# A change to a kernel

A Trainium2 kernel in raw Bass. Each change is traced through the code before it is run; then its result is given, and at the end why.

## The inputs

The reference program's inputs, by name, type and shape:

~~~text
x: float32 [4, 512, 512]
fside_BxSxS_0: float32 [4, 512, 512]
cond_512: float32 [4, 128]
L0_cond_w: float32 [512]
L0_cond_u: float32 [512]
L0_attn_Wq: float32 [512, 512]
L0_attn_Wk: float32 [512, 512]
L0_attn_Wv: float32 [512, 512]
L0_attn_Wg: float32 [512, 512]
L0_attn_Wo: float32 [512, 512]
L0_attn_gamma: float32 [512]
L0_attn_beta: float32 [512]
L0_cond2_w: float32 [512]
L0_cond2_u: float32 [512]
L0_ffn_gate_weight: float32 [16, 512]
L0_ffn_e_score_correction_bias: float32 [16]
L0_ffn_gate_proj: float32 [16, 352, 512]
L0_ffn_up_proj: float32 [16, 352, 512]
L0_ffn_down_proj: float32 [16, 512, 352]
L0_ffn_shared_gate_w: float32 [704, 512]
L0_ffn_shared_up_w: float32 [704, 512]
L0_ffn_shared_down_w: float32 [512, 704]
L1_cond_w: float32 [512]
L1_cond_u: float32 [512]
L1_attn_W_in: float32 [2192, 512]
L1_attn_W_theta: float32 [32, 512]
L1_attn_W_lambda: float32 [16, 512]
L1_attn_W_out: float32 [512, 1024]
L1_attn_B_bias: float32 [1, 64]
L1_attn_C_bias: float32 [1, 64]
L1_attn_A_log: float32 [16]
L1_attn_D_param: float32 [16]
L1_attn_dt_bias: float32 [16]
L1_cond2_w: float32 [512]
L1_cond2_u: float32 [512]
L1_ffn_gate_w: float32 [2048, 512]
L1_ffn_up_w: float32 [2048, 512]
L1_ffn_down_w: float32 [512, 2048]
~~~

## The kernel

This version passes the check below. Parts that the changes do not touch are left out, as marked.

~~~python
from contextlib import ExitStack
import concourse.bass as bass
from concourse import mybir
import numpy as np
F32 = mybir.dt.float32
F32R = mybir.dt.float32r
BF16 = mybir.dt.bfloat16
U32 = mybir.dt.uint32
ALU = mybir.AluOpType
ACT = mybir.ActivationFunctionType
AX = mybir.AxisListType
P = 128
NB, T, D = 4, 512, 512
NC = D // P
NT = T // P
LAYERS = 4
GH, GK = 16, 32
HPC = P // GK
NL, NLM = 7, 4
NE, EI, NSH = 16, 352, 2
ST = -(-NSH * EI // P)
MT = ST + NE * EI // P
GUW, DW = 2 * NC * P, D
TOPK = 6
SLOTS = 256
NTL = (NB * T * TOPK + NE * (SLOTS - 1)) // SLOTS
CAP = NB * T
EC = -(-EI // P)
SH, SP_, SN = 16, 64, 64
DI = SH * SP_
FI = 2048
FB = FI // 512
QB = 32
MAGIC = 12582912.0
E4M3_LOW = 1.5 * 2.0 ** 14
TWO_PI = (6.28125, float(np.float32(2 * np.pi - 6.28125)),
          2 * np.pi - 6.28125 - float(np.float32(2 * np.pi - 6.28125)))
class Event:
    def __init__(self, sem, per, unit=1, before=0):
        self.sem, self.per, self.unit, self.before = sem, per, unit, before
    def at(self, b, k):
        return (b * self.per + k + self.before) * self.unit
def constant_table():
# ... lines 44 to 66 left out
    parts["low16"] = np.tile(np.tril(np.ones((NE, NE)), -1).reshape(1, -1), (P, 1))
    parts["low4"] = np.tile(np.tril(np.ones((4, 4)), -1).reshape(1, -1), (P, 1))
    expert = np.arange(NE)
    parts["ebase"] = np.tile(expert * CAP - 1.0, (P, 1))
    parts["eidx"] = np.tile(expert, (P, 1))
    parts["cidx"] = np.tile(np.arange(TOPK), (P, 1))
    parts["jidx"] = np.tile(np.arange(NTL), (P, 1))
    parts["tokid"] = np.arange(NB * NT) * P + np.arange(P)[:, None]
    parts["eps"] = np.tile(np.array([[1e-5, 1.1920929e-07, 1.0, 0.0]]), (P, 1))
# ... lines 76 to 80 left out
def value_selectors():
    selv = np.zeros((P, GK, HPC, GK), np.float32)
    for h in range(HPC):
        for v in range(GK):
            selv[h * GK + v, v, h, :] = 1.0
    return selv.reshape(P, -1)
def expert_rows():
    sel = np.zeros((3, NE, NE * EI), np.float32)
    for e in range(NE):
        sel[:, e, e * EI:(e + 1) * EI] = 1.0
    return sel.reshape(3 * NE, -1)
def build(nc, A, out, scratch_fq, scratch_mx):
    cat, ctab = constant_table()
    U = mybir.dt.uint32
    d_wo = nc.dram_tensor("scratch_wo", [P, NC * D], F32, kind="Internal").ap()
    d_gb = nc.dram_tensor("scratch_gb", [P, 2 * NC], F32, kind="Internal").ap()
    d_x = nc.dram_tensor("scratch_x", [NB, P, NC, T], F32, kind="Internal").ap()
    d_h = nc.dram_tensor("scratch_h", [NB * T, D], F32, kind="Internal").ap()
    d_r = nc.dram_tensor("scratch_r", [NB, 2, P, NC, T], F32, kind="Internal").ap()
    d_gu = nc.dram_tensor("scratch_gu", [NE, P, 2 * NC, EI], F32, kind="Internal").ap()
    d_ids = nc.dram_tensor("scratch_ids", [NE * CAP, 1], U, kind="Internal").ap()
    d_y = nc.dram_tensor("scratch_y", [NTL * SLOTS, D], F32, kind="Internal").ap()
    ctx = ExitStack()
    with ctx:
        def sb(name, cols, parts=P):
            return ctx.enter_context(nc.sbuf_tensor("sb_" + name, [parts, cols], F32))
        def ev(name, per, unit=1, before=0):
            return Event(ctx.enter_context(nc.semaphore(name)), per, unit, before)
        def series(name, steps, once=False):
            sem = ctx.enter_context(nc.semaphore(name))
            return [Event(sem, 0 if once else steps, 1, i) for i in range(steps)]
        banks = [ctx.enter_context(nc.psum_tensor(f"bank{i}", [P, 512], F32)) for i in range(8)]
        def bank(i, rows=P):
            return banks[i][0:rows, :]
        passed = ctx.enter_context(nc.semaphore("passed"))
        def hold(eng):
            eng.sem_inc(passed, 1)
        const = sb("const", ctab.shape[1])
        def cst(name, rows=P):
            a, n = cat[name]
            return const[0:rows, a:a + n]
# ... lines 122 to 124 left out
        R = [sb(f"ratio{i}", NC * T) for i in range(LAYERS)]
        small = sb("small", 1024)
        pos = [0]
        def carve(n, parts=P):
            pos[0] += n
            return small[0:parts, pos[0] - n:pos[0]]
# ... lines 131 to 158 left out
        NTK = NT * TOPK
# ... lines 160 to 165 left out
        WCOLS = 17408
        work = sb("work", WCOLS)
        def w(a, n, parts=P):
            assert a + n <= WCOLS, (a, n)
            return work[0:parts, a:a + n]
        RCOLS = 12288
# ... lines 172 to 183 left out
        NPAIR = N1 + NB * NC
# ... lines 185 to 208 left out
        NU = NB * NC
# ... lines 210 to 258 left out
        NYG = 6
# ... lines 260 to 310 left out
        def ch(ap, c):
            return ap[:, c * T:(c + 1) * T]
        def r3(ap, n):
            return ap.rearrange("p (a n) -> p a n", n=n)
        def tile_of(x, k):
            return x[:, 0:NC * T].rearrange("p (c t) -> p c t", c=NC)[:, :, k * P:(k + 1) * P]
# ... lines 317 to 328 left out
        PIECES = (3, 1, 0, 2)
        OB = (1, 2, 3, 7)
# ... lines 331 to 354 left out
        NIN, NQV = 4, 3
        PQ = 2048
# ... lines 357 to 362 left out
        NFQ, NMX = 26, 48
        NPREP = NFQ + NMX
# ... lines 365 to 413 left out
        def unit_of(m):
            if m < N1:
                return m // NC // 2, m // NC % 2, m % NC
            return (m - N1) // NC, 2, m % NC
        LAST = NTL - 3
        def ratio_steps(j):
            a, b = (NB * NC * 6 * min(i, LAST) // LAST for i in (j, j + 1))
            return range(a, b)
        def prep_tiles(j):
            a, b = (NPREP * min(max(i, 0), LAST) // LAST for i in (j, j + 1))
            return range(a, b)
        block = ctx.enter_context(nc.Block())
        @block.sync
        def _(sp):
# ... lines 428 to 438 left out
            def load_piece(c, i):
                m = PIECES[i]
                sp.dma_start(gw[:, m, :, :], A["w_qkvg"][c][:, m, :, :]).then_inc(ld_gw.sem, 16)
            def load_f(m):
                b, _, c = unit_of(m)
                if m >= 2:
                    sp.wait_ge(r_done.sem, r_done.at(m - 2, 1))
                sp.dma_start(fch[m % 2], A["fT"][b][c]).then_inc(ld_f[m % 2].sem, 16)
            def lay_out(e):
                n = 0
                while n < EI:
                    t, at = divmod(ST * P + e * EI + n, P)
                    k = min(P - at, EI - n)
                    src = A["moe_w"][t][:, 0:GUW].rearrange("p (a o) -> p a o", o=P)[:, :, at:at + k]
                    sp.dma_start(d_gu[e][:, :, n:n + k], src).then_inc(relaid.sem, 16)
                    n += k
            pieces = sum((ST * P + (e + 1) * EI - 1) // P - (ST * P + e * EI) // P + 1 for e in range(NE))
            load_f(0)
            load_f(1)
            sp.dma_start(r3(X1[0], T), A["xT"][0]).then_inc(ld_x.sem, 16)
            for i in range(4):
# ... lines 460 to 465 left out
            for m in range(2, 6):
                load_f(m)
            def store_r(m):
                b, _, c = unit_of(m)
                sp.wait_ge(r_done.sem, r_done.at(m, 1))
                for g in range(2):
                    sp.dma_start(d_r[b, g][:, c, :], ch(R[g], c)).then_inc(st_r[m % 2].sem, 16)
            def load_prep(i):
                if i >= NIN:
                    sp.wait_ge(prep_q.sem, i - NIN + 1)
                sp.dma_start(pin[i % NIN], A["w_fq"][i] if i < NFQ else A["w_mx"][i - NFQ])\
                  .then_inc(prep_ld[i % NIN].sem, 16)
            def store_prep(i):
                s = i % 2
                sp.wait_ge(prep_c.sem, i + 1)
                if i < NFQ:
                    dst = scratch_fq[i // 4][:, :, (i % 4) * P:(i % 4 + 1) * P]
                else:
                    k = i - NFQ
                    dst = scratch_mx[k // 12][(k // 4) % 3][:, :, (k % 4) * P:(k % 4 + 1) * P]
                sp.dma_start(dst, r3(pt_[s], P)).then_inc(prep_st[s].sem, 16)
            rows = d_ids.rearrange("(q p s) o -> q p (s o)", p=P, s=2)
            moe_rows = A["moe_w"].rearrange("t p n -> (t p) n")
            experts = {}
            def load_gate_up(j):
                e = sp.value_load(tile_tab[0][0:1, j:j + 1], min_val=0, max_val=NE - 1)
                q = sp.value_load(tile_tab[1][0:1, j:j + 1], min_val=0, max_val=NE * CAP // SLOTS - 1)
                experts[j] = e
                sp.dma_start(idx[j % 4], rows[bass.DynSlice(q, 1)].rearrange("a p s -> (a p) s"))\
                  .then_inc(ld_ix[j % 4].sem, 16)
                sp.dma_start(egu[j % 3][:, :, 0:EI], d_gu[bass.DynSlice(e, 1)].rearrange("a p n o -> (a p) n o"))\
                  .then_inc(ld_eg[j % 3].sem, 16)
            def load_down(j):
                e = experts.pop(j)
                a = e * EI + ST * P
                d3 = r3(edn[j % 3], D)
                sp.dma_start(d3[:, 0:2, :], moe_rows[bass.DynSlice(a, 2 * P), GUW:GUW + DW]
                             .rearrange("(m p) n -> p m n", p=P)).then_inc(ld_ed[j % 3].sem, 16)
                sp.dma_start(d3[0:EI - 2 * P, 2, :], moe_rows[bass.DynSlice(a + 2 * P, EI - 2 * P), GUW:GUW + DW])\
                  .then_inc(ld_ed[j % 3].sem, 16)
            def first_tiles():
                sp.wait_ge(e_tab.sem, e_tab.at(0, 1))
                for i in range(2):
                    sp.wait_ge(ids_put[i].sem, ids_put[i].at(1, NTK))
                sp.wait_ge(relaid.sem, 16 * pieces)
                for j in range(2):
                    sp.wait_ge(e_pad[j].sem, e_pad[j].at(0, 1))
                    load_gate_up(j)
                    load_down(j)
            for b in range(NB):
                if b + 1 < NB:
                    if b:
                        sp.wait_ge(st_x1.sem, st_x1.at(b - 1, 1))
                    sp.dma_start(r3(X1[(b + 1) % 2], T), A["xT"][b + 1]).then_inc(ld_x.sem, 16)
                for c in range(1, NC + 1):
                    u = b * NC + c
                    for i in range(4):
                        sp.wait_ge(g_proj.sem, g_proj.at(u - 1, i + 1))
                        if u < NU:
                            load_piece(c % NC, i)
                    lay_out(b * NC + c - 1)
                    load_f(2 * NC * b + NC + c + 1)
                for t in range(NT):
                    sp.wait_ge(m_hrow.sem, m_hrow.at(b, t + 1))
                    sp.dma_start(d_h[b * T + t * P:b * T + (t + 1) * P, :], hrow[t % 2])\
                      .then_inc(st_h[t % 2].sem, 16)
                if b == NB - 1:
                    first_tiles()
                else:
                    for c in range(NC):
                        load_f(2 * NC * (b + 1) + c + 2)
                sp.wait_ge(x1b.sem, x1b.at(b, NC))
                sp.dma_start(d_x[b], r3(X1[b % 2], T)).then_inc(st_x1.sem, 16)
            for i in range(NIN):
                load_prep(i)
            sp.wait_ge(e_pad[2].sem, e_pad[2].at(0, 1))
            load_gate_up(2)
            load_down(2)
            for j in range(NTL):
                for r in ratio_steps(j - 1) if j else ():
                    if r % 6 == 5:
                        m = N1 + r // 6
                        store_r(m)
                        if m + 2 < NPAIR:
                            load_f(m + 2)
                for i in prep_tiles(j - 1):
                    if i + NIN < NPREP:
                        load_prep(i + NIN)
                for i in prep_tiles(j - 2):
                    store_prep(i)
                if j + 3 < NTL:
                    sp.wait_ge(e_up.sem, e_up.at(j, 2))
                    load_gate_up(j + 3)
                if 1 <= j < NTL - 2:
                    sp.wait_ge(e_down.sem, e_down.at(j - 1, 2))
                    load_down(j + 2)
                for jj in ([j - 1] if j else []) + ([j] if j == NTL - 1 else []):
                    sp.wait_ge(e_y.sem, e_y.at(jj, 2))
                    sp.dma_start(d_y[jj * SLOTS:(jj + 1) * SLOTS, :].rearrange("(p s) d -> p (s d)", s=2), yo[jj % 2])\
                      .then_inc(st_y[jj % 2].sem, 16)
            for i in range(2):
                sp.wait_ge(prep_st[i].sem, 16 * (NPREP // 2))
                sp.wait_ge(st_r[i].sem, 32 * (NB * NC // 2))
            def load_batch(b):
                sp.dma_start(r3(xb[:, :], T), d_x[b]).then_inc(ld_xb.sem, 16)
                sp.dma_start(r3(R[2][:, :], T), d_r[b, 0]).then_inc(ld_r2.sem, 16)
            def load_r3(b):
                sp.dma_start(r3(R[3][:, :], T), d_r[b, 1]).then_inc(ld_r3.sem, 16)
            sp.wait_ge(st_x1.sem, st_x1.at(NB - 1, 1))
# ... lines 575 to 577 left out
            for b in range(NB):
                for m in (2, 0, 1, 3):
                    if b and m == 2:
                        sp.wait_ge(f_down.sem, f_down.at(b - 1, FB - 1))
                    if b and m == 3:
                        sp.wait_ge(f_down.sem, f_down.at(b - 1, FB))
                    sp.dma_start(wzx[:, m, :, :], scratch_fq[m]).then_inc(ld_sw.sem, 16)
# ... lines 585 to 590 left out
                for ib in range(FB):
# ... lines 592 to 598 left out
                    sp.dma_start(fw[s], scratch_mx[ib].rearrange("m p c o -> p m c o")).then_inc(ld_fw[s].sem, 16)
                    if ib == 1 and b + 1 < NB:
                        load_batch(b + 1)
                        sp.dma_start(wm6, scratch_fq[6][:, :, 0:256]).then_inc(ld_sm.sem, 16)
# ... lines 603 to 606 left out
        def _(pe):
# ... lines 608 to 610 left out
            def project(u, i):
                c, m = u % NC, PIECES[i]
                if c and i == 0:
                    pe.wait_ge(ld_gw.sem, ld_gw.at(u, 4))
                if c and i >= 2:
                    pe.wait_ge(g_evac.sem, g_evac.at(u, i - 1))
                elif c > 1:
# ... lines 618 to 646 left out
            def key_transposes(u):
                pe.wait_ge(g_upd.sem, g_upd.at(u, NL))
                pe.wait_ge(g_dv.sem, g_dv.at(u, 1))
                for k in range(NT - 1):
                    mm = pe.transpose(bank(7)[:, k * P:(k + 1) * P], kS[u % 2][:, k * P:(k + 1) * P], idn)
                mm.then_inc(g_kt.sem, 1)
            def states(u):
                pe.wait_ge(g_ktm.sem, g_ktm.at(u, 1))
                for k in range(NT - 1):
                    mm = pe.matmul(bank(7)[:, k * P:(k + 1) * P], ktm[:, k * P:(k + 1) * P],
                                   Vt[u % 2][:, k * P:(k + 1) * P], start=True, stop=True)
                mm.then_inc(g_kv.sem, 1)
            def same_step(u):
                pe.wait_ge(g_pool.sem, g_pool.at(u, 2))
                if u % NC:
                    pe.wait_ge(g_sbd.sem, g_sbd.at(u - 1, 1))
                for k in range(NT):
                    mm = pe.matmul(bank(7)[:, 384 + k * HPC:384 + (k + 1) * HPC], qk[:, k * P:(k + 1) * P],
                                   cst("own_head")[:, ::GK], start=True, stop=True)
                mm.then_inc(g_d.sem, 1)
            def values(u, blocks):
                if 0 in blocks:
                    pe.wait_ge(g_rect.sem, g_rect.at(u, NL - NLM))
                    pe.wait_ge(g_mrg.sem, g_mrg.at(u, NLM))
                    if u:
                        pe.wait_ge(y_evac.sem, y_evac.at(u - 1, 1))
                for k in blocks:
                    for h in range(HPC):
                        a = k * P + h * GK
                        pe.matmul(bank(6)[h * GK:(h + 1) * GK, k * P:(k + 1) * P], Vt[u % 2][:, a:a + GK],
                                  Am[u % 2][:, (k * HPC + h) * P:(k * HPC + h + 1) * P], start=(k == 0), stop=False)
            def values_end(u):
                for k in range(NT):
                    pe.matmul(bank(6)[:, k * P:(k + 1) * P], dv[:, k * P:(k + 1) * P], idn, start=False, stop=False)
                pe.wait_ge(g_sbd.sem, g_sbd.at(u, 1))
                for k in range(NT - 1):
                    mm = pe.matmul(bank(6)[:, (k + 1) * P:(k + 2) * P], Sbd[:, k * P:(k + 1) * P],
                                   qc[:, k * P:(k + 1) * P], start=False, stop=(k == NT - 2))
                mm.then_inc(g_y.sem, 1)
            def chunk(b, c):
                u = b * NC + c
                for i in range(NL):
                    scores(u, i)
                    if i == 0 and c:
                        key_transposes(u - 1)
                    if i == 1 and c:
                        states(u - 1)
                    if i < 3 and c < NC - 1:
                        project(u + 1, i)
                    if i == 3:
                        same_step(u)
                    if i in (3, 4) and c:
                        values(u - 1, range(2 * i - 6, 2 * i - 4))
                    if i == 4 and c:
                        values_end(u - 1)
                    if i == 5 and c < NC - 1:
                        project(u + 1, 3)
                    if b == 0 and c == NC - 1 and i < NC:
                        if i == 0:
                            pe.wait_ge(ld_wo.sem, 32)
# ... lines 707 to 750 left out
                def shared_down(j):
                    pe.wait_ge(m_prod.sem, m_prod.at(b, j + 1))
                    for oc in range(NC):
                        mm = pe.matmul(bank(oc), shw[j][:, GUW + oc * P:GUW + (oc + 1) * P], inter[j % 2],
                                       start=(j == 0), stop=(j == ST - 1))
                    mm.then_inc(m_down.sem, 1)
# ... lines 757 to 791 left out
            GA, GB, UC, YB, XB, QB_ = 4, 5, 6, (0, 1), (2, 3), 7
            def expert_x(j):
                pe.wait_ge(e_rows[j % 2].sem, 32 * (j // 2 + 1))
                for s in range(2):
                    if j:
                        pe.wait_ge(e_xt.sem, e_xt.at(j - 1, s + 1))
                    for c in range(NC):
                        mm = pe.transpose(bank(XB[s])[:, c * P:(c + 1) * P], hg[j % 2][:, s, c * P:(c + 1) * P], idn)
                    mm.then_inc(e_x.sem, 1)
            def expert_in(j, which, m, dst):
                for k in range(NC):
                    mm = pe.matmul(dst, egu[j % 3][:, which * NC + k, m * P:(m + 1) * P], xt[j % 2][:, k, :],
                                   start=(k == 0), stop=(k == NC - 1))
                return mm
            def expert_down(j):
                pe.wait_ge(e_int.sem, j + 1)
                pe.wait_ge(ld_ed[j % 3].sem, 32 * (j // 3 + 1))
                for s in range(2):
                    if j:
                        pe.wait_ge(e_y.sem, e_y.at(j - 1, s + 1))
                    for m in range(EC):
                        mm = pe.matmul(bank(YB[s]), einter[j % 2][:, m * SLOTS + s * P:m * SLOTS + (s + 1) * P],
                                       edn[j % 3][:, m * D:(m + 1) * D], start=(m == 0), stop=(m == EC - 1))
                    mm.then_inc(e_down.sem, 1)
            def prep_transpose(i):
                pe.wait_ge(prep_q.sem, i + 1)
                if i:
                    pe.wait_ge(prep_c.sem, i)
                for c in range(4):
                    mm = pe.transpose(bank(QB_)[:, c * P:(c + 1) * P], pq[i % 2][:, c * P:(c + 1) * P], idn)
                mm.then_inc(prep_t.sem, 1)
# ... lines 823 to 847 left out
            def combine(b, k):
                pe.wait_ge(y_sum.sem, y_sum.at(b, k + 1))
                if k:
                    pe.wait_ge(x2_ready.sem, x2_ready.at(b, k))
                for c in range(NC):
                    mm = pe.transpose(bank(7)[:, c * P:(c + 1) * P], yacc[k % 2][:, c * P:(c + 1) * P], idn)
                mm.then_inc(y_tr.sem, 1)
# ... lines 855 to 857 left out
            for b in range(NB):
# ... lines 859 to 908 left out
                def cs_bcast(k, g):
                    for hh in range(4):
                        h = g * 4 + hh
                        mm = pe.matmul(bank(5 + g % 2)[:, hh * P:(hh + 1) * P], idn[0:SH, h:h + 1].to_broadcast([SH, P]),
                                       cst_[:, k * P:(k + 1) * P], start=True, stop=True)
                    mm.then_inc(s_csb.sem, 1)
                def diagonal(k, g):
                    pe.wait_ge(s_m.sem, s_m.at(b, k * 4 + g + 1))
                    for hh in range(4):
                        h = g * 4 + hh
                        mm = pe.matmul(bank(h // 8)[:, (h % 8) * SP_:(h % 8 + 1) * SP_],
                                       Md[:, g % 2, hh * P:(hh + 1) * P],
                                       Xg[k % 2][:, h * SP_:(h + 1) * SP_], start=True, stop=True)
                    mm.then_inc((s_yd if g == 3 else s_mu).sem, 1)
                def y_transposes(k):
                    pe.wait_ge(s_yn.sem, s_yn.at(b, k + 1))
                    for i in range(8):
                        mm = pe.transpose(bank(2 + i // 4)[:, (i % 4) * P:(i % 4 + 1) * P],
                                          Yt[k % 2][:, i * P:(i + 1) * P], idn)
                    mm.then_inc(s_tr.sem, 1)
# ... lines 929 to 988 left out
                def x_transpose(t):
                    pe.wait_ge(h_tile.sem, h_tile.at(b, t + 1))
                    if t:
                        pe.wait_ge(f_vx.sem, f_vx.at(b, t))
                    for c in range(NC):
                        mm = pe.transpose(bank(7)[:, c * P:(c + 1) * P], ch(hT, c)[:, t * P:(t + 1) * P], idn)
                    mm.then_inc(f_tx.sem, 1)
                def xq_transpose(t):
                    pe.wait_ge(f_qx.sem, f_qx.at(b, t + 1))
                    if t == 1:
                        pe.wait_ge(f_xT.sem, f_xT.at(b, 1))
                    elif t > 1:
                        pe.wait_ge(f_hT.sem, f_hT.at(b, t - 1))
                    for c in range(NC):
                        mm = pe.transpose(bank(6)[:, c * P:(c + 1) * P], fqx[t % 2][:, c * P:(c + 1) * P], idn)
                    mm.then_inc(f_tq.sem, 1)
# ... lines 1005 to 1008 left out
                def f_transposes(i):
                    pe.wait_ge(f_q.sem, f_q.at(b, i + 1))
                    if i < NT - 1:
                        pe.wait_ge(f_xT.sem, f_xT.at(b, i + 2))
                    else:
                        pe.wait_ge(f_hT.sem, f_hT.at(b, i))
                    for c in range(4):
                        mm = pe.transpose(bank(6)[:, c * P:(c + 1) * P], fq[i % 2][:, c * P:(c + 1) * P], idn)
                    mm.then_inc(f_tr.sem, 1)
                def f_downs(ib):
                    pe.wait_ge(f_hT.sem, f_hT.at(b, (ib + 1) * NT))
                    for oc in range(NC):
                        for i in range(4):
                            mm = pe.matmul(bank(oc), fw[ib % 2][:, 2, i, oc * P:(oc + 1) * P], hqT[ib % 2][:, i, :],
                                           start=(ib == 0 and i == 0), stop=(ib == FB - 1 and i == 3))
                    mm.then_inc(f_down.sem, 1)
                for ib in range(FB):
                    pe.wait_ge(ld_fw[ib % 2].sem, ld_fw[ib % 2].at(b, ib // 2 + 1))
                    for t in range(NT):
# ... lines 1028 to 1046 left out
                        if i + 2 < NT:
                            x_transpose(i + 2)
                        if b + 1 < NB and i >= 7 and i % 2 and i < 15:
                            combine(b + 1, (i - 7) // 2)
                        if t == 1 and ib:
                            f_downs(ib - 1)
                f_transposes(FB * NT - 1)
                f_downs(FB - 1)
        def ratio_exps(act, m, second):
            if second:
                act.wait_ge(r_min2.sem, r_min2.at(m, 1))
                act.activation(eup[:, T:2 * T], fmin_u, ACT.Exp).then_inc(r_exp2.sem, 1)
            else:
                act.wait_ge(r_min.sem, r_min.at(m, 1))
                act.activation(ekp[:, T:2 * T], fmin_e, ACT.Exp)
                act.activation(eup[:, T:2 * T], fmin_u, ACT.Exp).then_inc(r_exp.sem, 1)
        @block.scalar
        def _(act):
# ... lines 1065 to 1071 left out
            def sigmoids0(b):
                act.wait_ge(ld_x.sem, 16 * (b + 1))
                if b:
                    act.wait_ge(g_proj.sem, g_proj.at(b * NC - 1, 4))
                for c in range(NC):
                    act.activation(ch(hT, c), ch(X1[b % 2], c), ACT.Sigmoid).then_inc(sig0.sem, 1)
            def exps(m):
                act.wait_ge(r_min.sem, r_min.at(m, 1))
                act.activation(ekp[:, T:2 * T], fmin_e, ACT.Exp)
                act.activation(eup[:, T:2 * T], fmin_u, ACT.Exp).then_inc(r_exp.sem, 2)
            exps(0)
            sigmoids0(0)
            for m in range(1, NC + 1):
                exps(m)
            def evacuate(u, i):
                c, m = u % NC, PIECES[i]
                act.wait_ge(g_proj.sem, g_proj.at(u, i + 1))
                if m == 0 and u >= 2:
                    act.wait_ge(g_pool.sem, g_pool.at(u - 2, 2))
                src = bank(i % 2 if c else PB0[m])
                dst = (qS, kS, Vt, aS)[m][u % 2]
                if m == 3:
                    q = act.activation(dst, src, ACT.Sigmoid)
                elif m == 0:
                    q = act.activation(dst, src, ACT.Copy, scale=float(GK) ** -0.5)
                else:
                    q = act.activation(dst, src, ACT.Copy)
                q.then_inc(g_evac.sem, 1)
            def spread(u):
                act.wait_ge(g_pool.sem, g_pool.at(u, 1))
                for h in range(HPC):
                    r = slice(h * GK, (h + 1) * GK)
                    q = act.activation(qe[u % 2][r, h * T:(h + 1) * T], qa[r, :], ACT.Copy)
                q.then_inc(g_qe.sem, 1)
            def rectangles(u, i):
                act.wait_ge(g_s.sem, g_s.at(u, i + 1))
                if i == NLM:
                    act.wait_ge(g_mrg.sem, g_mrg.at(u, NLM))
                size, first = 1 << i, 2 + (u * NL + i) % 2 * 2
                dst = Am[u % 2].rearrange("p (g n a l) -> p g n a l", g=16, a=2, l=size)
                for half in range(2):
                    src = bank(first + half).rearrange("p (g n l) -> p g n l", g=8, l=size)
                    for n in range(P // 2 // size):
                        r = slice(2 * size * n, 2 * size * n + size)
                        q = act.activation(dst[r, 8 * half:8 * half + 8, n, 1, :], src[r, :, n, :], ACT.Copy)
                q.then_inc(g_rect.sem, 1)
            def carry_over(u):
                act.wait_ge(g_upd.sem, g_upd.at(u, NL))
                for h in range(HPC):
                    r = slice(h * GK, (h + 1) * GK)
                    act.activation(qc[r, :], qe[u % 2][r, h * T + P:(h + 1) * T], ACT.Copy)
                act.wait_ge(g_kt.sem, g_kt.at(u, 1))
                act.activation(ktm, bank(7)[:, 0:3 * P], ACT.Copy).then_inc(g_ktm.sem, 1)
            def y_out(u):
                act.wait_ge(g_y.sem, g_y.at(u, 1))
                act.activation(ch(yT, u % NC), bank(6), ACT.Copy).then_inc(y_evac.sem, 1)
            for b in range(NB):
                for i in range(4):
                    evacuate(b * NC, i)
                spread(b * NC)
                for c in range(NC):
                    u = b * NC + c
                    if c:
                        carry_over(u - 1)
                    if c + 1 < NC:
                        for i in range(3):
                            evacuate(u + 1, i)
                    elif b == 0:
                        act.wait_ge(wo_beta.sem, wo_beta.at(0, 1))
                        act.activation(wob, bank(1)[:, 0:NC], ACT.Copy)
                        for k in range(NC):
                            q = act.activation(wo[:, k, :], wo[:, k, :], ACT.Copy, scale=gb[:, k:k + 1])
                        q.then_inc(wo_scaled.sem, 1)
                    rectangles(u, 4)
                    if c:
                        y_out(u - 1)
                    if c + 1 < NC:
                        spread(u + 1)
                    rectangles(u, 5)
                    if c + 1 < NC:
                        evacuate(u + 1, 3)
                    if u + 1 < NU:
                        exps(2 * NC * b + NC + c + 1)
                    rectangles(u, 6)
                carry_over(b * NC + NC - 1)
                y_out(b * NC + NC - 1)
                for c in range(NC):
                    act.wait_ge(ln_cent.sem, ln_cent.at(b, c + 1))
                    act.activation(ch(ysq, c), ch(yT, c), ACT.Square).then_inc(ln_sq.sem, 1)
                act.wait_ge(ln_var.sem, ln_var.at(b, 1))
                act.activation(sdv, bank(6), ACT.Sqrt, bias=eps_ln).then_inc(ln_sd.sem, 1)
                for c in range(NC):
                    act.wait_ge(x1a.sem, x1a.at(b, c + 1))
                    act.activation(ch(h1, c), ch(X1[b % 2], c), ACT.Sigmoid).then_inc(sig1.sem, 1)
                act.wait_ge(m_logit.sem, m_logit.at(b, 1))
                act.activation(comb, bank(7)[:, 0:NT * NE], ACT.Sigmoid).then_inc(m_score.sem, 1)
                for t in range(NT):
                    act.wait_ge(m_ht.sem, m_ht.at(b, t + 1))
                    if b or t >= 2:
                        act.wait_ge(st_h[t % 2].sem, st_h[t % 2].at(b, t // 2))
                    act.activation(hrow[t % 2], bank(4 + t % 2), ACT.Copy).then_inc(m_hrow.sem, 1)
                if b + 1 < NB:
                    sigmoids0(b + 1)
                for j in range(ST):
                    act.wait_ge(m_gate.sem, m_gate.at(b, j + 1))
                    if j >= 2:
                        act.wait_ge(m_prod.sem, m_prod.at(b, j - 1))
                    act.activation(sgt[j % 2], bank(4), ACT.Silu).then_inc(m_silu.sem, 1)
                    for n in range(4 * j, 4 * j + 4):
                        if n % 6 == 5 and b + 1 < NB:
                            exps(2 * NC * (b + 1) + n // 6 + 1)
            def scale_groups(i):
                act.wait_ge(prep_s.sem, i + 1)
                if i < NFQ:
                    for g in range(4):
                        q = act.activation(pv[i % NQV][:, g * P:(g + 1) * P], pin[i % NIN][:, g * P:(g + 1) * P],
                                           ACT.Copy, scale=pamx[i % NQV][:, g:g + 1])
                    act.drain()
                    q = act.activation(pv[i % NQV], pv[i % NQV], ACT.Copy, bias=MAGIC)
                else:
                    q = act.activation(pm[i % NQV], pv[i % NQV], ACT.Copy, scale=2.0 ** 20)
                q.then_inc(prep_a.sem, 1)
            def expert_xt(j):
                for s in range(2):
                    act.wait_ge(e_x.sem, e_x.at(j, s + 1))
                    if j >= 2:
                        act.wait_ge(e_up.sem, e_up.at(j - 2, 2))
                    act.activation(xt[j % 2][:, :, s * P:(s + 1) * P], r3(bank(2 + s), P), ACT.Copy)\
                       .then_inc(e_xt.sem, 1)
            def expert_y(j):
                for s in range(2):
                    act.wait_ge(e_down.sem, e_down.at(j, s + 1))
                    if j >= 2:
                        act.wait_ge(st_y[j % 2].sem, 16 * (j // 2))
                    else:
                        act.wait_ge(st_x1.sem, st_x1.at(NB - 1, 1))
                    act.activation(yo[j % 2][:, s * D:(s + 1) * D], bank(s), ACT.Copy).then_inc(e_y.sem, 1)
            expert_xt(0)
            for j in range(NTL):
                if j:
                    act.wait_ge(e_int.sem, j)
                act.wait_ge(e_gate.sem, e_gate.at(j, 1))
# ... lines 1214 to 1231 left out
            def sigmoid2(b, k):
                act.wait_ge(x2_ready.sem, x2_ready.at(b, k + 1))
                act.activation(tile_of(hT, k), tile_of(X2[b % 2], k), ACT.Sigmoid).then_inc(sig2.sem, 1)
            for k in range(NT):
                sigmoid2(0, k)
            for b in range(NB):
# ... lines 1238 to 1271 left out
                def decay_exp(k, g):
                    act.wait_ge(s_diff.sem, s_diff.at(b, k * 4 + g + 1))
                    act.activation(Md[:, g % 2, :], Md[:, g % 2, :], ACT.Exp).then_inc(s_exp.sem, 1)
                def normalise(k):
                    act.wait_ge(s_yr.sem, s_yr.at(b, k + 1))
                    act.activation(Yt[k % 2], Yt[k % 2], ACT.Copy, scale=ss[:, 2:3]).then_inc(s_yn.sem, 1)
                def y_evacuate(k):
                    act.wait_ge(s_tr.sem, s_tr.at(b, k + 1))
                    for i in range(2):
                        q = act.activation(ynT8[:, 4 * i:4 * i + 4, k * P:(k + 1) * P], r3(bank(2 + i), P), ACT.Copy)
                    q.then_inc(s_ynT.sem, 1)
# ... lines 1283 to 1300 left out
                for i in range(FB * NT + 1):
                    if b + 1 < NB and i >= 8 and i % 2 == 0 and i < 16:
                        sigmoid2(b + 1, (i - 8) // 2)
                    if i < NT:
# ... lines 1305 to 1311 left out
                    if i:
                        ib, t = (i - 1) // NT, (i - 1) % NT
                        act.wait_ge(f_tr.sem, f_tr.at(b, i))
                        if t == 0 and ib >= 2:
                            act.wait_ge(f_down.sem, f_down.at(b, ib - 1))
                        act.activation(hqT[ib % 2][:, :, t * P:(t + 1) * P], r3(bank(6), P), ACT.Copy)\
# ... lines 1318 to 1358 left out
            def collect(b):
                for n in range(NTK):
                    k = b * NTK + n
                    if k >= NYG:
                        pool.wait_ge(y_acc.sem, k - NYG + 1)
                    pool.indirect_dma_start(yg[k % NYG], None, d_y,
                                            bass.IndirectOffsetOnAxis(ap=physu[:, k:k + 1], axis=0))\
                        .then_inc(y_rows[k % NYG].sem, 16)
# ... lines 1367 to 1371 left out
                def per_head(dst, src, factor):
                    rows = dst.shape[0]
                    f3 = factor.unsqueeze(2).to_broadcast([rows, SH, SP_])
                    return pool.tensor_tensor(r3(dst, SP_), r3(src, SP_), f3, ALU.mult)
# ... lines 1376 to 1401 left out
        def _(dve):
            tt, ts, stt = dve.tensor_tensor, dve.tensor_scalar, dve.scalar_tensor_tensor
            def bcast(ap, n):
                return ap.unsqueeze(2).to_broadcast([ap.shape[0], ap.shape[1], n])
# ... lines 1406 to 1418 left out
            def quantise(dst, src, v, m, amx):
                nbk = 512 // QB
                quantise_head(src, v, m, amx)
                dve.drain()
                tt(v, v, m, ALU.add)
                dve.drain()
                tt(v, v, m, ALU.subtract)
                dve.drain()
                return tt(r3(dst, QB), r3(v, QB), bcast(amx[:, nbk:2 * nbk], QB), ALU.mult)
# ... lines 1428 to 1437 left out
            def ratio_start(m):
                _, g0, c = unit_of(m)
                f = fch[m % 2]
                dve.wait_ge(ld_f[m % 2].sem, 16 * (m // 2 + 1))
                ts(fmin_e, f, 30.0, None, ALU.min)
                ts(fmin_u, f, wu4[:, g0, 1, c:c + 1], 30.0, ALU.add, ALU.min).then_inc(r_min.sem, 1)
            def ratio_step(r):
# ... lines 1445 to 1468 left out
                else:
                    dve.reciprocal(nb2[:, 0:T], eup[:, T:2 * T])
                    dve.drain()
                    if m >= N1 + NC and step == 2:
                        dve.wait_ge(st_r[m % 2].sem, 32 * ((m - N1 - NC) // 2 + 1))
                    q = stt(out=ch(R[g % 2], c), in0=eup[:, 0:T], scalar=oscale[:, b:b + 1], in1=nb2[:, 0:T],
# ... lines 1475 to 1484 left out
            def gate0(b):
                for c in range(NC):
                    dve.wait_ge(sig0.sem, sig0.at(b, c + 1))
                    q = tt(ch(hT, c), ch(hT, c), ch(R[0], c), ALU.mult)
                q.then_inc(h0_ready.sem, 1)
            def ratio_piece(n):
                m, piece = divmod(n, 6)
                b, g, c = unit_of(m)
                dk = decay3[:, b, g * NC + c:g * NC + c + 1]
                if piece == 0:
                    dve.wait_ge(r_exp.sem, r_exp.at(m, 1))
                    tt(ekp[:, 0:T], ekp[:, T:2 * T], fch[m % 2], ALU.mult)
                    tt(eup[:, 0:T], eup[:, T:2 * T], fch[m % 2], ALU.mult)
                elif piece <= 2:
                    half = slice((piece - 1) * T, piece * T)
                    src = ekp[:, half]
                    dve.tensor_tensor_scan(nf2[:, half], dk.to_broadcast([P, T]), src, 0.0, ALU.mult, ALU.add)
                    dve.tensor_tensor_scan(nb2[:, half][:, ::-1], dk.to_broadcast([P, T]), src[:, ::-1], 0.0,
                                           ALU.mult, ALU.add)
                elif piece == 3:
                    nf, nb = r3(nf2, T)[:, :, 0:T - 1], r3(nb2, T)[:, :, 1:T]
                    stt(out=nf, in0=nb, scalar=dk, in1=nf, op0=ALU.mult, op1=ALU.add)
                    dve.drain()
                    tt(eup, eup, nf2, ALU.add)
                elif piece == 4:
                    ts(eup[:, T:2 * T], eup[:, T:2 * T], 1e-8, None, ALU.max)
                    dve.drain()
                    dve.reciprocal(nb2[:, 0:T], eup[:, T:2 * T])
                else:
                    stt(out=ch(R[g], c), in0=eup[:, 0:T], scalar=oscale[:, b:b + 1], in1=nb2[:, 0:T],
                        op0=ALU.mult, op1=ALU.mult).then_inc(r_done.sem, 2)
                    dve.drain()
                    ratio_start(m + 1)
                dve.drain()
            ratio_start(0)
            for n in range(6 * NC):
                ratio_piece(n)
            gate0(0)
            def attention(b):
                def level(u, i):
                    size = 1 << i
                    now = tot[i - 1] if i else aS[u % 2]
                    now2 = r3(now, 2)
                    n = T // 2 // size
                    dve.wait_ge(g_s.sem, g_s.at(u, i + 1))
                    if i == 0:
                        dve.wait_ge(g_pool.sem, g_pool.at(u, 2))
                    late = qe[u % 2].rearrange("p (h n a l) -> p h n a l", h=HPC, a=2, l=size)[:, :, :, 1, :]
                    tt(late, late, now2[:, :, 0].unsqueeze(1).unsqueeze(3).to_broadcast([P, HPC, n, size]), ALU.mult)
                    early = kS[u % 2].rearrange("p (n a l) -> p n a l", a=2, l=size)[:, :, 0, :]
                    tt(early, early, bcast(now2[:, :, 1], size), ALU.mult).then_inc(g_upd.sem, 1)
                    tt(tot[i], now2[:, :, 0], now2[:, :, 1], ALU.mult)
                    if i < NLM:
                        if i == 0 and u >= 2:
                            dve.wait_ge(g_y.sem, g_y.at(u - 2, 1))
                        first = 2 + (u * NL + i) % 2 * 2
                        dst = Am[u % 2].rearrange("p (g n a l) -> p g n a l", g=16, a=2, l=size)
                        mask = cst(f"pairs{i}").bitcast(U32).rearrange("p (n l) -> p n l", l=size).unsqueeze(1)\
                            .to_broadcast([P, 8, P // 2 // size, size])
                        for half in range(2):
                            q = dve.copy_predicated(dst[:, 8 * half:8 * half + 8, :, 1, :], mask,
                                                    bank(first + half).rearrange("p (g n l) -> p g n l", g=8, l=size))
                        q.then_inc(g_mrg.sem, 1)
                    dve.drain()
                def block_states(u):
                    dve.wait_ge(g_kv.sem, g_kv.at(u, 1))
                    own = cst("own_head").unsqueeze(1).to_broadcast([P, NT - 1, P])
                    q = tt(r3(Sbd, P), r3(bank(7)[:, 0:3 * P], P), own, ALU.mult)
                    for k in range(1, NT - 1):
                        dve.drain()
                        a, e = Sbd[:, (k - 1) * P:k * P], Sbd[:, k * P:(k + 1) * P]
                        q = stt(out=e, in0=a, scalar=tot[NL - 1][:, k:k + 1], in1=e, op0=ALU.mult, op1=ALU.add)
                    q.then_inc(g_sbd.sem, 1)
                    dve.drain()
                def same_step(u):
                    dve.wait_ge(g_d.sem, g_d.at(u, 1))
                    dve.wait_ge(g_evac.sem, g_evac.at(u, 4))
                    if u:
                        dve.wait_ge(g_y.sem, g_y.at(u - 1, 1))
                    tt(r3(dv, GK), r3(Vt[u % 2], GK), bcast(bank(7)[:, 384:400], GK), ALU.mult).then_inc(g_dv.sem, 1)
                for c in range(NC):
                    u = b * NC + c
                    for i in range(NL):
                        level(u, i)
                        if i == 2 and c:
                            block_states(u - 1)
                        if i == 5:
                            same_step(u)
                        if i < 6:
                            ratio_piece(6 * (2 * NC * b + NC + c) + i)
                block_states(b * NC + NC - 1)
                dve.wait_ge(ln_mean.sem, ln_mean.at(b, 1))
                for c in range(NC):
                    tt(ch(yT, c), ch(yT, c), bank(0), ALU.subtract).then_inc(ln_cent.sem, 1)
                dve.wait_ge(ln_sd.sem, ln_sd.at(b, 1))
                dve.reciprocal(sdv, sdv)
                dve.drain()
                x = X1[b % 2]
                for oc in range(NC):
                    dve.wait_ge(o_done.sem, o_done.at(b, oc + 1))
                    tt(ch(ysq, oc), bank(OB[oc]), sdv, ALU.mult)
                    dve.drain()
                    stt(out=ch(x, oc), in0=ch(ysq, oc), scalar=wob[:, oc:oc + 1], in1=ch(x, oc),
                        op0=ALU.add, op1=ALU.add).then_inc(x1a.sem, 1)
                dve.drain()
                for c in range(NC):
                    dve.wait_ge(sig1.sem, sig1.at(b, c + 1))
                    q = tt(ch(h1, c), ch(h1, c), ch(R[1], c), ALU.mult)
                q.then_inc(h1_ready.sem, 1)
            def route(b):
                sc = comb
                sfc, pr, grp, gcm, grk = rk[:, 64:128], rk[:, 128:224], rk[:, 224:240], rk[:, 240:304], rk[:, 304:320]
                gcm2, rnk, wsum, mask = rk[:, 320:384], rk[:, 384:448], rk[:, 512:520], rk[:, 448:512]
                cmp, cmp2 = rk[:, 1024:2048], rk[:, 2048:3072]
                dve.wait_ge(m_score.sem, m_score.at(b, 1))
                tt(r3(sfc, NE), r3(sc, NE), gate_bias.unsqueeze(1).to_broadcast([P, NT, NE]), ALU.add)
                dve.drain()
                s4, p6 = r3(sfc, 4), r3(pr, 6)
                tt(p6[:, :, 0:3], s4[:, :, 0:3], s4[:, :, 1:4], ALU.add)
                tt(p6[:, :, 3:5], s4[:, :, 0:2], s4[:, :, 2:4], ALU.add)
                tt(p6[:, :, 5:6], s4[:, :, 0:1], s4[:, :, 3:4], ALU.add)
                dve.drain()
                dve.tensor_reduce(grp, p6, AX.X, ALU.max)
                dve.drain()
                def ranks(val, n, c1, c2, low, rank):
                    v3 = r3(val, n)
                    others = v3.unsqueeze(2).to_broadcast([P, NT, n, n])
                    own = v3.unsqueeze(3).to_broadcast([P, NT, n, n])
                    f4 = [x.rearrange("p (t i j) -> p t i j", t=NT, i=n) for x in (c1, c2)]
                    lw = low.rearrange("p (i j) -> p i j", i=n).unsqueeze(1).to_broadcast([P, NT, n, n])
                    tt(f4[0], others, own, ALU.is_gt)
                    tt(f4[1], others, own, ALU.is_ge)
                    dve.drain()
                    tt(f4[1], f4[1], lw, ALU.mult)
                    dve.drain()
                    tt(c1, c1, c2, ALU.max)
                    dve.drain()
                    dve.tensor_reduce(rank, r3(c1, n), AX.X, ALU.add)
                    dve.drain()
                ranks(grp, 4, gcm, gcm2, cst("low4"), grk)
                ts(grk, grk, 1.5, None, ALU.is_lt)
                dve.drain()
# ... lines 1627 to 1646 left out
                def pick(dst, src):
                    tt(picked, choice, src, ALU.mult)
                    dve.drain()
                    dve.tensor_reduce(dst[:, b * NTK:(b + 1) * NTK], r3(cmp2[:, 0:NTK * NE], NE), AX.X, ALU.add)
                    dve.drain()
# ... lines 1652 to 1672 left out
            def tile_tables():
# ... lines 1674 to 1701 left out
                NALL = NB * NTK
# ... lines 1703 to 1716 left out
            def pads(i):
                dve.memset(egu[i][:, :, EI:EC * P], 0.0)
                dve.memset(edn[i][:, 2 * D:3 * D], 0.0).then_inc(e_pad[i].sem, 1)
            for b in range(NB):
# ... lines 1721 to 1725 left out
                for j in range(ST):
# ... lines 1727 to 1739 left out
                    if not last:
                        for n in range(4 * j, 4 * j + 4):
                            ratio_piece(12 * NC * (b + 1) + n)
                if not last:
                    gate0(b + 1)
# ... lines 1745 to 1818 left out
            def add_routed(b, k):
                if k == 0:
                    dve.wait_ge(ld_xb.sem, 16 * (b + 1))
                dve.wait_ge(y_tr.sem, y_tr.at(b, k + 1))
                tt(tile_of(X2[b % 2], k), tile_of(xb, k), r3(bank(7), P), ALU.add).then_inc(x2_ready.sem, 1)
            def gate2(b, k):
                if k == 0:
                    dve.wait_ge(ld_r2.sem, 16 * (b + 1))
                dve.wait_ge(sig2.sem, sig2.at(b, k + 1))
                tt(tile_of(hT, k), tile_of(hT, k), tile_of(R[2], k), ALU.mult).then_inc(h2_ready.sem, 1)
# ... lines 1829 to 1835 left out
            for b in range(NB):
# ... lines 1837 to 1908 left out
                def residual_tile(k):
                    dve.wait_ge(s_out.sem, s_out.at(b, k + 1))
                    tt(tile_of(X2[b % 2], k), tile_of(X2[b % 2], k), r3(bank(7), P), ALU.add).then_inc(x3_ready.sem, 1)
                for k in range(NT):
                    def differences(g):
                        dve.wait_ge(s_csb.sem, s_csb.at(b, k * 4 + g + 1))
                        if g >= 2:
                            dve.wait_ge(s_mu.sem, s_mu.at(b, k * 3 + g - 1))
                        tt(r3(Md[:, g % 2, :], P), r3(bank(5 + g % 2), P),
                           bcast(tm[:, k, 2, g * 4:(g + 1) * 4], P), ALU.subtract).then_inc(s_diff.sem, 1)
                    def masked(g):
                        dve.wait_ge(s_exp.sem, s_exp.at(b, k * 4 + g + 1))
                        m3 = r3(Md[:, g % 2, :], P)
                        stt(out=m3, in0=m3, scalar=10000.0, in1=Gm[:, k, :].unsqueeze(1).to_broadcast([P, 4, P]),
                            op0=ALU.min, op1=ALU.mult).then_inc(s_m.sem, 1)
                        dve.drain()
# ... lines 1925 to 1977 left out
                def quantise_x(t):
                    dve.wait_ge(f_tx.sem, f_tx.at(b, t + 1))
                    if t >= 2:
                        dve.wait_ge(f_qx.sem, f_qx.at(b, t - 1))
                    v, m = fxv[t % 2], fxm[t % 2]
                    quantise_head(bank(7), v, m, fxamx[t % 2])
                    dve.drain()
                    tt(v, v, m, ALU.add).then_inc(f_vx.sem, 1)
                quantise_x(0)
                quantise_x(1)
                for i in range(FB * NT):
# ... lines 1989 to 1996 left out
                    if i + 2 < NT:
                        quantise_x(i + 2)
                    if b + 1 < NB and i >= 4 and i % 2 and i < 13:
                        weigh(b + 1, (i - 5) // 2)
                    if b + 1 < NB and i >= 7 and i % 2 and i < 15:
                        add_routed(b + 1, (i - 7) // 2)
                    if b + 1 < NB and i >= 8 and i % 2 == 0 and i < 16:
                        gate2(b + 1, (i - 8) // 2)
                dve.wait_ge(f_down.sem, f_down.at(b, FB))
# ... lines 2006 to 2011 left out
    def channel_major(x):
        return ct(x.transpose(0, 2, 1).reshape(NB, NC, P, T).transpose(0, 2, 1, 3))
    def per_channel(v):
        return v.reshape(NC, P).T
    def k_major(wt):
        o, k = wt.shape
        return wt.T.reshape(k // P, P, o).transpose(1, 0, 2)
# ... lines 2019 to 2028 left out
    def by_value(v):
        return v.reshape(NC, HPC, GK // 4, 4, *v.shape[1:]).swapaxes(1, 3).reshape(v.shape)
# ... lines 2031 to 2054 left out
def kernel(**inputs):
    import concourse.bacc as _bacc
    from concourse.bass_utils import run_bass_kernel_spmd as _run
    nc = _bacc.Bacc("TRN2", target_bir_lowering=False, num_devices=1)
    arrays = host_arrays({k: np.asarray(v) for k, v in inputs.items()})
    A = {k: nc.dram_tensor(k, list(v.shape), F32, kind="ExternalInput").ap() for k, v in arrays.items()}
    out = nc.dram_tensor("out", [NB, P, NC, T], F32, kind="ExternalOutput").ap()
    fq = nc.dram_tensor("scratch_fq", [7, P, 4, 512], F32, kind="Internal").ap()
    mx = nc.dram_tensor("scratch_mx", [FB, 3, P, 4, 512], F32, kind="Internal").ap()
    build(nc, A, out, fq, mx)
    got = _run(nc, [arrays], core_ids=[0]).results[0]["out"]
    return np.ascontiguousarray(got.transpose(0, 2, 1, 3).reshape(NB, D, T).transpose(0, 2, 1))
~~~

## The check

Each version is built for the chip and then run in the instruction-level simulator with its race detector on. The run must end, and the outputs must be finite and agree with the reference within bounds. A version can fail by a data race, a semaphore race, a deadlock, NaN or inf, wrong values, a read of memory that it has not written, or a refusal by the build. The simulator fills memory that was never written with NaN and refuses most reads of bytes that still belong to an earlier tile.

## Change 1, to the kernel above

~~~diff
--- before.py
+++ after.py
@@ -1133,15 +1133,21 @@
                     u = b * NC + c
                     if c:
                         carry_over(u - 1)
+                    if c == 1:
+                        exps(2 * NC * b + NC + c)
                     if c + 1 < NC:
                         for i in range(3):
                             evacuate(u + 1, i)
+                            if c == 2 and i == 0:
+                                exps(2 * NC * b + NC + c)
                     elif b == 0:
                         act.wait_ge(wo_beta.sem, wo_beta.at(0, 1))
                         act.activation(wob, bank(1)[:, 0:NC], ACT.Copy)
                         for k in range(NC):
                             q = act.activation(wo[:, k, :], wo[:, k, :], ACT.Copy, scale=gb[:, k:k + 1])
                         q.then_inc(wo_scaled.sem, 1)
+                    if c == 3:
+                        exps(2 * NC * b + NC + c)
                     rectangles(u, 4)
                     if c:
                         y_out(u - 1)
@@ -1150,8 +1156,6 @@
                     rectangles(u, 5)
                     if c + 1 < NC:
                         evacuate(u + 1, 3)
-                    if u + 1 < NU:
-                        exps(2 * NC * b + NC + c + 1)
                     rectangles(u, 6)
                 carry_over(b * NC + NC - 1)
                 y_out(b * NC + NC - 1)
@@ -1163,6 +1167,8 @@
                 for c in range(NC):
                     act.wait_ge(x1a.sem, x1a.at(b, c + 1))
                     act.activation(ch(h1, c), ch(X1[b % 2], c), ACT.Sigmoid).then_inc(sig1.sem, 1)
+                if b + 1 < NB:
+                    exps(2 * NC * (b + 1))
                 act.wait_ge(m_logit.sem, m_logit.at(b, 1))
                 act.activation(comb, bank(7)[:, 0:NT * NE], ACT.Sigmoid).then_inc(m_score.sem, 1)
                 for t in range(NT):
@@ -1562,6 +1568,7 @@
                     if u:
                         dve.wait_ge(g_y.sem, g_y.at(u - 1, 1))
                     tt(r3(dv, GK), r3(Vt[u % 2], GK), bcast(bank(7)[:, 384:400], GK), ALU.mult).then_inc(g_dv.sem, 1)
+                r0 = 6 * (2 * NC * b + NC)
                 for c in range(NC):
                     u = b * NC + c
                     for i in range(NL):
@@ -1570,12 +1577,16 @@
                             block_states(u - 1)
                         if i == 5:
                             same_step(u)
-                        if i < 6:
-                            ratio_piece(6 * (2 * NC * b + NC + c) + i)
+                        if i < 5:
+                            ratio_piece(r0 + 5 * c + i)
+                ratio_piece(r0 + 20)
                 block_states(b * NC + NC - 1)
+                ratio_piece(r0 + 21)
                 dve.wait_ge(ln_mean.sem, ln_mean.at(b, 1))
                 for c in range(NC):
                     tt(ch(yT, c), ch(yT, c), bank(0), ALU.subtract).then_inc(ln_cent.sem, 1)
+                for n in (22, 23):
+                    ratio_piece(r0 + n)
                 dve.wait_ge(ln_sd.sem, ln_sd.at(b, 1))
                 dve.reciprocal(sdv, sdv)
                 dve.drain()
~~~

### Trace

1. The hunks in order.
 - ACT, `if c == 1: exps(2 * NC * b + NC + c)` after `carry_over(u - 1)`: touches ekp, eup, fmin_e, fmin_u, r_min, r_exp.
 - ACT, inside the evacuate loop at c == 2, i == 0: the same `exps` for c = 2.
 - ACT, `if c == 3:` before `rectangles(u, 4)`: the same for c = 3.
 - ACT, `exps(... + c + 1)` removed after `evacuate(u + 1, 3)`, together with its `u + 1 < NU` guard.
 - ACT, `exps(2 * NC * (b + 1))` added after the h1 sigmoids.
 - DVE, `r0` defined; five pieces per chunk instead of six (`r0 + 5 * c + i`, i < 5).
 - DVE, pieces r0+20, 21, 22 and 23 moved behind the chunk loop, around `block_states` and the `ln_cent` subtraction. They touch ekp, eup, nf2, nb2, R, fch, r_done and r_min.
 The sync queue and the tensor queue are not edited.

2. Does ACT still issue each `exps` once and in order? For b = 0 the prologue gives m = 0 to 4. Then c = 1 gives 5, c = 2 gives 6, c = 3 gives 7, and the line after the sigmoids gives 8. The shared loop gives 9 to 12 at n = 5, 11, 17, 23. For b = 1 the next are 13, 14, 15, 16. For b = 3 they are 29, 30, 31, and `b + 1 < NB` leaves 32 out, as `u + 1 < NU` did. The sequence is the same.

3. Does DVE still issue each piece once and in order? Here r0 = 6*(8b+4). For b = 0, c = 0 gives m4 pieces 0 to 4. Chunk 1 gives m4 piece 5 at i = 0, then m5 pieces 0 to 3. Chunk 2 gives m5 piece 4 at i = 0, m5 piece 5 at i = 1, then m6 pieces 0 to 2. Chunk 3 gives m6 pieces 3, 4, 5 at i = 0, 1, 2, then m7 pieces 0 and 1. The tail gives m7 pieces 2 to 5. All 24 are covered and ordered, and each still ends in `dve.drain()`.

4. Can `exps(m)` overwrite ekp or eup while pieces of m-1 still read them? `exps(m)` waits on `r_min.at(m, 1)`, which `ratio_start(m)` increments inside piece 5 of m-1, behind that piece's `dve.drain()`. In the other direction piece 0 waits on `r_exp.at(m, 1)`. This handshake does not depend on where the pieces sit.

5. Does `exps(5)` at c = 1 hang? It needs m4 piece 5, on DVE after `level(1, 0)`. That level needs `g_s.at(1, 1)` and `g_pool.at(1, 2)`. ACT has passed `spread(1)` and `carry_over(0)` by then. PE gives the score step first in chunk 1, before `project(2, 0)`. No visible wait there leads back to ACT's later work.

6. Who else waits for a moved piece? Piece 5 increments r_done, and SP's `load_f(m)` contains `sp.wait_ge(r_done.sem, r_done.at(m - 2, 1))`. SP issues in order:
 `for c in range(1, NC + 1)`: four times wait on `g_proj.at(u - 1, i + 1)` and `load_piece(c % NC, i)`, then `lay_out`, then `load_f(2 * NC * b + NC + c + 1)`.
 For b = 0: c = 1 loads the gw pieces of chunk 1, then calls load_f(6), which waits for m4. c = 2 loads the pieces of chunk 2, then calls load_f(7), which waits for m5. Only then does c = 3 load the pieces of chunk 3. So a late piece 5 delays weights, not only f.

7. First trip, chunk 1. PE runs scores(1, 0), key_transposes(0), project(2, 0). The projection has `if c and i == 0: pe.wait_ge(ld_gw.sem, ld_gw.at(u, 4))`, so it needs chunk 2's pieces, so load_f(6) must be past, so m4 piece 5 must be done. DVE does that after `level(1, 0)`, which needs only scores(1, 0), already given. It goes through, with nothing to spare.

8. Middle trip, chunk 2. PE runs scores(2, 0), key_transposes(1), then `if i < 3 and c < NC - 1: project(u + 1, i)`, that is project(3, 0), and only afterwards scores(2, 1). project(3, 0) has u % NC = 3 and i = 0, so it waits on `ld_gw.at(3, 4)`, all four pieces of chunk 3. SP issues those after load_f(7), which is blocked on `r_done.at(5, 1)`.
 Who gives it? m5 piece 5 is number r0 + 11 = r0 + 5*2 + 1, so DVE runs it at c = 2, i = 1, after `level(2, 1)`. That level begins with `dve.wait_ge(g_s.sem, g_s.at(u, i + 1))`, here g_s.at(2, 2), the signal of scores(2, 1), which sits behind project(3, 0) on PE.
 The ring is: PE project(3, 0) waits for SP's chunk 3 pieces; SP waits in load_f(7) for DVE's m5 piece 5; DVE waits in level(2, 1) for PE's scores(2, 1).

9. Can r_done's threshold be met without m5? `r_done` is created in left-out lines. Attention pieces add 2 per m through `r_done`, in piece 5. A threshold that guards `fch[m % 2]` against the reader of m-2 lies above the count reached before m5 piece 5. A lower one would let load_f(7) overwrite fch[1] while m5 reads it.
 Could ld_gw already be full? `load_piece` writes `gw[:, m, :, :]`, a single slot per piece with no chunk index, so chunk 3's pieces cannot be loaded before chunk 2's projections, and the loop's wait on g_proj.at(2, i + 1) says the same. The bodies of `scores` and part of `project` are left out; the wait on ld_gw is printed.

10. Did the earlier order avoid the ring? There m5 = NC + 1 ran wholly in chunk 1, its piece 5 after `level(1, 5)`, which needs scores(1, 5). PE gives that before chunk 2 begins, so chunk 3's weights were requested before project(3, 0) had to have them. The change moves the release by two score steps beyond that limit.

11. Remaining places. ACT in chunk 2 stops in `evacuate(3, 0)` on g_proj.at(3, 1), which project(3, 0) never gives, so it breaks no link of the ring. In the tail, load_f(9) would wait for m7 piece 5, behind ln_mean. SP's later d_h stores come after it, but execution does not get that far in batch 0. No new operand shape or memory appears.

12. The forecast: the ring in step 8 is fixed by program order on three queues and by semaphores, so it closes on every schedule, in batch 0, chunk 2. No earlier fault was found: the ekp/eup handshake holds and chunk 1 goes through. The run should stop with PE, SP, DVE and then ACT waiting.

Verdict before the run: it deadlocks (chance of passing: 4 in 100).

### Result

The version deadlocked.

~~~text
DeadlockException: Deadlock detected!
simulate(): machine quiescent with 15 timeline(s) still parked — deadlock:
  Core 0: PE waits for SP, SP waits for DVE, DVE waits for PE.
  Core 0: PE is stuck at I-4351 (EventSemaphore, just before kernel.py:626): ld_gw (Sem138) is 192 and must be >= 256. SP I-122 (DMACopy, kernel.py:441) would add 16, but comes 1 instruction after I-120, where SP is
~~~

## Trying a fix

Step 8 found it: 256 is `ld_gw.at(3, 4)`, awaited by `project(3, 0)`; the last missing 64 are chunk 3's four pieces, the first being I-122. SP's I-120 is likely `load_f(7)`'s wait. Requesting the next chunk's weights before that wait breaks the ring.

~~~diff
--- before.py
+++ after.py
@@ -525,5 +525,7 @@
                             load_piece(c % NC, i)
                     lay_out(b * NC + c - 1)
-                    load_f(2 * NC * b + NC + c + 1)
+                    if c > 1:
+                        load_f(2 * NC * b + NC + c)
+                load_f(2 * NC * (b + 1) + 1)
                 for t in range(NT):
                     sp.wait_ge(m_hrow.sem, m_hrow.at(b, t + 1))
~~~

Chunk 3's pieces now wait only for m4 and `project(2, i)`, all reachable before `project(3, 0)`. Loads 6, 7 and 8 move one iteration later, still ahead of `ratio_start` at m5, m6 and m7; load 9 keeps its place, and order and counts stay. The remaining risk is the tail: m7's pieces use `nf2` and `nb2` near the normalisation, and their left-out layout may overlap its buffers. That keeps the estimate below certainty. Chance of passing: 77 in 100.

The patched version passed the check.

The run confirms that the ring is gone and that moving loads 6 to 8 behind the next chunk's weight requests is enough; it was not run on a chip. The patch cures the fault and leaves the new piece schedule whole. It gives up requesting those three `fT` tiles one iteration earlier. The forecast's worry about `nf2` and `nb2` was a guess at left-out lines, and the check found no fault there.

## Why change 1 failed

The deciding rule is from the code: each queue issues in order, so a semaphore wait also holds back every instruction behind it, here the weight loads. Before the change the same `load_f` line was safe, because six pieces per chunk ended m5 in chunk 1. A chip would hang too; the Trainium skill on debugging hangs lists unsatisfiable semaphore waits as a cause (not run).

The trace in hindsight. The forecast of the deadlock was right. Step 8 decided it, with the three queues and the `ld_gw` wait that the message gives.

Step 10's "by two score steps beyond that limit" holds only if it is counted from the start of chunk 2. Against `project(3, 0)`, the limit that matters, it is false: PE gives scores(2, 0) before it, so needing scores(2, 1) is one step beyond, and the move from `level(1, 5)` to `level(2, 1)` is three levels. Step 7's "needs only scores(1, 0)" leaves out `g_pool.at(1, 2)`, which `level(1, 0)` also waits for and step 5 names; the chunk 1 conclusion stands, since the run got as far as `project(3, 0)`.

Step 9 had to argue around the left-out declaration of `r_done`, and the bodies of `scores` and part of `project` were unseen. The result settles that `ld_gw` was short and that SP waited on DVE. A count of 192 is the twelve pieces of chunks 0 to 2, and between those and chunk 3's first piece the only wait of SP on DVE is the one in `load_f(7)`. ACT's stop, named in step 11, is not in the printed message. The tail that step 11 left unreached did run in the patched version, which passed with load_f(9) still waiting there for m7.

To carry over. When work is moved later on one engine, find every queue's waits on its completion and list what is queued behind them, then check that no engine needs any of that before it issues what the moved work itself waits for, directly or through other queues.
